# A change to a kernel

A Trainium2 kernel in raw Bass. Each change is traced through the code before it is run; then its result is given, and at the end why.

## The inputs

From the reference program:

~~~python
kernel_name = 'mk_xattn_seq_d2_seqx_r8_7bf2e2'
~~~

The reference program's inputs, by name, type and shape:

~~~text
x: float32 [4, 512, 160]
ctx_768: float32 [4, 77, 96]
L0_xattn_Wq: float32 [160, 160]
L0_xattn_Wk: float32 [96, 160]
L0_xattn_Wv: float32 [96, 160]
L0_xattn_Wq_ca: float32 [4, 160]
L0_xattn_Wk_ca: float32 [96, 160]
L0_xattn_Wv_ca: float32 [96, 160]
L0_xattn_Wout: float32 [160, 160]
L0_xattn_b_out: float32 [160]
L1_xattn_g1: float32 [160]
L1_xattn_be1: float32 [160]
L1_xattn_wq1: float32 [160, 1280]
L1_xattn_wk1: float32 [160, 1280]
L1_xattn_wv1: float32 [160, 1280]
L1_xattn_wo1: float32 [1280, 160]
L1_xattn_bo1: float32 [160]
L1_xattn_g2: float32 [160]
L1_xattn_be2: float32 [160]
L1_xattn_wq2: float32 [160, 1280]
L1_xattn_wk2: float32 [96, 1280]
L1_xattn_wv2: float32 [96, 1280]
L1_xattn_wo2: float32 [1280, 160]
L1_xattn_bo2: float32 [160]
L1_xattn_g3: float32 [160]
L1_xattn_be3: float32 [160]
L1_xattn_w_ff1: float32 [160, 1280]
L1_xattn_b_ff1: float32 [1280]
L1_xattn_w_ff2: float32 [640, 160]
L1_xattn_b_ff2: float32 [160]
~~~

## The kernel

This version passes the check below. Parts that the changes do not touch are left out, as marked.

~~~python
from contextlib import ExitStack
import numpy as np
import concourse.bass as bass
from concourse import mybir
F32 = mybir.dt.float32
F32R = mybir.dt.float32r
ALU = mybir.AluOpType
ACT = mybir.ActivationFunctionType
AX_X = mybir.AxisListType.X
B, S, D = 4, 512, 160
P = 128
QT = S // P
DT = D - P
# ... lines 14 to 20 left out
INNER = H1 * HD
# ... lines 22 to 29 left out
        self.sem = ctx.enter_context(nc.semaphore(name))
        self.per, self.credit, self.step = per, credit, step
    def at(self, b, k):
        return (b * self.per + (k + 1) + self.credit) * self.step
def over_batches(eng, body):
    for b in range(B):
        body(b, b < B - 1)
class NormStore:
    def __init__(self, ctx, nc, x):
# ... lines 39 to 44 left out
        self.hi, self.lo, self.tail = sb("y_hi", [P, S], F32R), sb("y_lo", [P, S], F32R), sb("y_tail", [3 * DT, S], F32R)
# ... lines 46 to 63 left out
class Norm:
    def __init__(self, store, i, gain, shift):
        self.before, self.gain, self.shift = i * B, gain, shift
        self.x, self.hat, self.full, self.full_tail = store.x, store.hat, store.full, store.full_tail
        self.hi, self.lo, self.tail, self.stats = store.hi, store.lo, store.tail, store.stats
# ... lines 69 to 73 left out
    def operands(self, b):
        return self.second if self.second and b % 2 else (self.hi, self.lo, self.tail)
# ... lines 76 to 95 left out
        pool.tensor_tensor(self.veps[:], self.moments[:, :, 1], self.eps[:], ALU.add).then_inc(self.s_veps.sem, 1)
        pool.wait_ge(self.s_veps.sem, self.s_veps.at(self.before + b, 0))
        pool.tensor_tensor(self.rstd[:], self.veps[:], self.half[:], ALU.pow).then_inc(self.s_rstd.sem, 1)
    def standardize(self, dve, b):
        dve.wait_ge(self.s_rstd.sem, self.s_rstd.at(self.before + b, 0))
        dve.wait_ge(self.s_turned.sem, self.s_turned.at(self.before + b, -1))
        for q in range(QT):
            dve.tensor_scalar(self.hat[:, q, :], self.x[:, bass.ds(b * QT + q, 1), :].rearrange("p a d -> p (a d)"),
                              self.moments[:, q, 0:1], self.rstd[:, q:q + 1], ALU.subtract, ALU.mult).then_inc(self.s_hat.sem, 1)
    def turn_main(self, pe, b, ident, bank, bank_free):
        pe.wait_ge(self.s_hat.sem, self.s_hat.at(self.before + b, QT - 1))
        bank_free()
        for q in range(QT):
            last = pe.transpose(bank[:, q * P:(q + 1) * P], self.hat[:, q, 0:P], ident[:])
        last.then_inc(self.s_turned.sem, 1)
    def turn_tail(self, pe, b, ident, bank, bank_free):
        bank_free()
        for q in range(QT):
            last = pe.transpose(bank[0:DT, q * P:(q + 1) * P], self.hat[:, q, P:D], ident[:])
        last.then_inc(self.s_turned.sem, 1)
    def turn(self, pe, b, ident, banks, bank_free):
        self.turn_main(pe, b, ident, banks[0], lambda: bank_free(0))
        self.turn_tail(pe, b, ident, banks[1], lambda: bank_free(1))
    def scale_main(self, act, b, bank):
        act.wait_ge(self.s_turned.sem, self.s_turned.at(self.before + b, 0))
        act.wait_ge(self.s_lo.sem, self.s_lo.at(self.before + b, -1))
        act.wait_ge(self.s_hi.sem, self.s_hi.at(self.before + b, -1))
        act.activation(self.full[:], bank, ACT.Identity, bias=self.shift[:, 0:1], scale=self.gain[:, 0:1]).then_inc(self.s_full.sem, 1)
    def scale_tail(self, act, b, bank):
        act.wait_ge(self.s_turned.sem, self.s_turned.at(self.before + b, 1))
        act.activation(self.full_tail[:], bank[0:DT, :], ACT.Identity, bias=self.shift[0:DT, 1:2], scale=self.gain[0:DT, 1:2]).then_inc(self.s_full.sem, 1)
    def scale(self, act, b, banks):
        self.scale_main(act, b, banks[0])
        self.scale_tail(act, b, banks[1])
    def round(self, act, b, operands_free):
        operands_free(act)
        hi, _, tail = self.operands(b)
        act.wait_ge(self.s_full.sem, self.s_full.at(self.before + b, 0))
        act.copy(hi[:], self.full[:]).then_inc(self.s_hi.sem, 1)
        act.wait_ge(self.s_full.sem, self.s_full.at(self.before + b, 1))
        act.copy(tail[0:DT, :], self.full_tail[:]).then_inc(self.s_hi.sem, 1)
        act.copy(tail[2 * DT:3 * DT, :], self.full_tail[:]).then_inc(self.s_hi.sem, 1)
    def scale_and_round(self, act, b, banks, operands_free):
        self.scale(act, b, banks)
        self.round(act, b, operands_free)
    def remainder(self, dve, b, operands_free):
        operands_free(dve)
        hi, lo, tail = self.operands(b)
        dve.wait_ge(self.s_hi.sem, self.s_hi.at(self.before + b, 0))
        dve.tensor_tensor(lo[:], self.full[:], hi[:].bitcast(F32), ALU.subtract).then_inc(self.s_lo.sem, 1)
        dve.wait_ge(self.s_hi.sem, self.s_hi.at(self.before + b, 1))
        dve.tensor_tensor(tail[DT:2 * DT, :], self.full_tail[:], tail[0:DT, :].bitcast(F32), ALU.subtract).then_inc(self.s_lo.sem, 1)
    def ready(self, pe, b):
        pe.wait_ge(self.s_hi.sem, self.s_hi.at(self.before + b, 2))
        pe.wait_ge(self.s_lo.sem, self.s_lo.at(self.before + b, 1))
    def project(self, pe, bank, w, c0, n=P):
        c = slice(c0, c0 + n)
        pe.matmul(bank, w.hi[:, c], self.hi[:], start=True, stop=False)
        pe.matmul(bank, w.hi[:, c], self.lo[:], start=False, stop=False)
        pe.matmul(bank, w.lo[:, c], self.hi[:], start=False, stop=False)
        return pe.matmul(bank, w.tail[:, c], self.tail[:], start=False, stop=True)
    def project_tokens(self, pe, bank, w, c0, q, n=P):
        c, t = slice(c0, c0 + n), slice(q * P, (q + 1) * P)
        pe.matmul(bank, self.hi[:, t], w.hi[:, c], start=True, stop=False)
        pe.matmul(bank, self.lo[:, t], w.hi[:, c], start=False, stop=False)
        pe.matmul(bank, self.hi[:, t], w.lo[:, c], start=False, stop=False)
        return pe.matmul(bank, self.tail[:, t], w.tail[:, c], start=False, stop=True)
class Overlaid:
    def __init__(self, main, tail):
        self.main, self.tail = main, tail
class Split:
    LOADS, ROUNDED, REST = 4, 2, 2
    def __init__(self, ctx, nc, name):
        sb = lambda n, s: ctx.enter_context(nc.sbuf_tensor(name + n, s, F32R))
        self.hi, self.lo, self.tail = sb("hi", [P, INNER]), sb("lo", [P, INNER]), sb("tail", [3 * DT, INNER])
    @staticmethod
    def load(sp, w, raw, loaded):
        sp.dma_start(raw.main[:, :], w[0:P, :]).then_inc(loaded, 16)
        for r in range(3):
            sp.dma_start(raw.tail[r * DT:(r + 1) * DT, :], w[P:D, :]).then_inc(loaded, 16)
# ... lines 176 to 185 stand in the diff
    LEAD = 2
    V_BUF = (0, 1, 2, 0, 1)
    V_BEFORE = (3 - 5, 4 - 5, 2 - 5, 0, 1)
    RING = 8
    LN_AT = 6
    TURN_MAIN, TURN_TAIL, ROUND_AT = 11, 13, 15
    Q, K, V = range(3)
    def over(step, b, j, n, more, *rest):
        if j < n:
            step(b, j, *rest)
        elif more:
            step(b + 1, j - n, *rest)
    with ExitStack() as ctx:
        sb = lambda n, s, d=F32: ctx.enter_context(nc.sbuf_tensor("sa_" + n, s, d))
        sig = lambda n, per, credit=0, step=1: Signal(ctx, nc, "sa_" + n, per, credit, step)
        q_parts = sb("q_parts", [P, 2, 2, S], F32R)
        k_parts = sb("k_parts", [P, 2, 2, S], F32R)
        v = sb("v", [P, 3, QT, 2 * P])
        probs = sb("probs", [P, 2, 2, QT, S])
        turned = sb("turned", [P, 2, 2, S])
        att = sb("att", [P, NPAIR, S])
        negmax = sb("negmax", [P, RING, 2])
        total = sb("total", [P, RING, 2])
        inverse = sb("inverse", [P, RING, 2])
        b_scores, b_turn, b_out, b_proj = [banks.pair(0), banks.pair(2)], banks[4:6], banks[6], banks[7]
        s_q = sig("q_projected", NPAIR, 2)
        s_k = sig("k_projected", NPAIR, 2)
        s_v = sig("v_projected", NPAIR, 2)
        s_qhi = sig("q_rounded", NPAIR)
        s_khi = sig("k_rounded", NPAIR)
        s_qlo = sig("q_rest", NPAIR, 2)
        s_klo = sig("k_rest", NPAIR, 2)
        s_vsb = sig("v_copied", NPAIR, 2)
        s_scores = sig("scores_made", NU, 2 * QT)
        s_max = sig("max_made", NU)
        s_exp = sig("exp_made", 2 * NU, 4)
        s_inv = sig("inverse_made", NU)
        s_norm = sig("probs_scaled", 2 * NU)
        s_noted = ctx.enter_context(nc.semaphore("sa_inverse_noted"))
        s_turn = sig("turned_made", 2 * NU, 4 * QT)
        s_evac = sig("turned_copied", NU, 2)
        s_evac_act = sig("turned_copied_act", NU, 2)
        s_pv = sig("pv_made", NU, 6 * QT)
        s_att = sig("att_copied", NPAIR, 1)
        s_o = sig("out_projected", 2, 2)
        s_bias = sig("bias_added", 1)
        s_x = sig("x_updated", 2, 2)
        def following(b, more):
            return (ln, b + 1, b + 1) if more else (next_ln, b + 1, 0)
        def wait_turned_copied(eng, b, u, e):
            s = s_evac_act if e == 1 else s_evac
            eng.wait_ge(s.sem, s.at(b, u))
        @block.tensor
        def _(pe):
            for s in (s_q, s_k, s_v, s_scores, s_turn, s_pv, s_o):
                pe.sem_inc(s.sem, s.credit)
            def project_q(b, j, bank=b_proj):
                ln.project(pe, bank, w_q, j * P).then_inc(s_q.sem, 1)
            def project_k(b, j, bank=b_proj):
                ln.project(pe, bank, w_k, j * P).then_inc(s_k.sem, 1)
            def project_v(b, j, bank=b_proj):
                for t in range(2):
                    last = ln.project_tokens(pe, bank[:, t * 2 * P:(t + 1) * 2 * P], w_v, j // 2 * 2 * P, j % 2 * 2 + t, 2 * P)
                last.then_inc(s_v.sem, 1)
            def next_q(b, j):
                if j == 0:
                    ln.ready(pe, b)
                pe.wait_ge(s_klo.sem, s_klo.at(b, j - 1))
                project_q(b, j)
            def next_v(b, j):
                pe.wait_ge(s_qlo.sem, s_qlo.at(b, j))
                project_v(b, j)
            def next_k(b, j):
                pe.wait_ge(s_vsb.sem, s_vsb.at(b, j))
                project_k(b, j)
            def scores(b, u):
                j, q = divmod(u, QT)
                if q == 0:
                    pe.wait_ge(s_qlo.sem, s_qlo.at(b, j))
                    pe.wait_ge(s_klo.sem, s_klo.at(b, j))
# ... lines 266 to 296 left out
            def project_out(q, first, end):
                for j in range(first, end):
# ... lines 299 to 352 left out
        def _(act):
            for s in (s_exp, s_att, s_evac_act):
                act.sem_inc(s.sem, s.credit)
            def operands_free(b):
                def wait(eng):
                    eng.wait_ge(s_k.sem, s_k.at(b, -1))
# ... lines 359 to 413 left out
        def _(dve):
            for s in (s_qlo, s_klo, s_vsb, s_evac, s_x):
                dve.sem_inc(s.sem, s.credit)
            def operands_free(b):
                def wait(eng):
                    eng.wait_ge(s_k.sem, s_k.at(b, -1))
                return wait
            def rest_q(b, j, bank=b_proj):
                dve.wait_ge(s_qhi.sem, s_qhi.at(b, j))
                dve.scalar_tensor_tensor(out=q_parts[:, j % 2, 1, :], in0=bank, scalar=SCALE1, in1=q_parts[:, j % 2, 0, :].bitcast(F32),
                                         op0=ALU.mult, op1=ALU.subtract).then_inc(s_qlo.sem, 1)
            def rest_k(b, j, bank=b_proj):
                dve.wait_ge(s_khi.sem, s_khi.at(b, j))
                dve.tensor_tensor(k_parts[:, j % 2, 1, :], bank, k_parts[:, j % 2, 0, :].bitcast(F32), ALU.subtract).then_inc(s_klo.sem, 1)
# ... lines 428 to 514 left out
        return lambda eng: eng.wait_ge(s_x.sem, s_x.at(B - 1, 1))
class Turns:
# ... lines 517 to 553 left out
    def wait_made(self, eng, item):
        eng.wait_ge(self.s_made, self.items.index(item) + 1)
    def copied(self, item):
        return self.s_dve if Turns.by_vector(item) else self.s_act
    def wait_copied(self, eng, item):
        same = [i for i in self.items if Turns.by_vector(i) == Turns.by_vector(item)]
        eng.wait_ge(self.copied(item), same.index(item) + 1)
def adapter(nc, t, x, ident, ctx_t, banks, splits, raws, later, last, next_ln):
    w = lambda n: t["L0_xattn_" + n]
    with ExitStack() as ctx:
# ... lines 564 to 602 left out
        columns = lambda c: slice(c * (INNER // B), (c + 1) * (INNER // B))
        chunks = {3 + n: divmod(n, B) for n in range(B * len(splits))}
# ... lines 605 to 609 left out
        s_ident, s_in, s_xrest, s_w, s_wq, s_wo, s_raw, s_later, s_last, s_ctx = (ctx.enter_context(nc.semaphore(f"ad_{n}_loaded")) for n in
            ("ident", "first_x", "other_x", "weights", "wq", "out_weights", "raw", "later", "last", "context"))
        s_zero = ctx.enter_context(nc.semaphore("ad_cleared"))
        s_zero_pad = ctx.enter_context(nc.semaphore("ad_pad_cleared"))
        s_rounded = sig("weights_rounded", 2)
        s_rest = sig("weights_rest", 2)
# ... lines 616 to 658 left out
        def _(sp):
# ... lines 660 to 679 left out
            for (weight, parts), raw in zip(splits, raws):
                parts.load(sp, weight, raw, s_raw)
            for tile, src in later:
                sp.dma_start(tile, src).then_inc(s_later, 16)
            sp.wait_ge(s_rest.sem, s_rest.at(len(chunks) - 1, 1))
# ... lines 685 to 876 left out
        def _(act):
# ... lines 878 to 946 left out
            for s in range(SLOTS):
# ... lines 948 to 967 left out
                if s in chunks:
                    i, c = chunks[s]
                    act.wait_ge(s_raw, 16 * Split.LOADS * len(splits))
                    splits[i][1].round(act, raws[i], columns(c), s_rounded.sem)
# ... lines 972 to 983 left out
                if s == NU + 1:
                    act.wait_ge(s_later, 16 * len(later))
                    next_ln.scale_and_round(act, 0, banks[0:2], lambda eng: None)
        @block.vector
        def _(dve):
# ... lines 989 to 1004 left out
            def max1(s):
                i = s % 2 * 2
                dve.wait_ge(s_s1.sem, s_s1.at(s, 0))
                dve.tensor_reduce(negmax1[:, i:i + 2], b_s1[0:CTX, :, :], AX_X, ALU.max, negate=True).then_inc(s_max1.sem, 1)
            def inverses1(s):
                i = s % 2 * 2
                dve.wait_ge(s_exp1.sem, s_exp1.at(s, 1))
                dve.reciprocal(inverse1[:, i:i + 2], total1[:, i:i + 2]).then_inc(s_inv1.sem, 1)
            def shift(u):
                s4 = b_small[:, :, 0:HG * SE].rearrange("p g (h k) -> p g h k", h=HG)
                m = top[:, u % 2, :].rearrange("p (g h) -> p g h", g=G)
                dve.wait_ge(s_s.sem, s_s.at(u, 0))
                dve.tensor_reduce(m, s4, AX_X, ALU.max).then_inc(s_max.sem, 1)
                dve.wait_ge(s_max.sem, s_max.at(u, 0))
                if u >= 2:
                    ring.wait_made(dve, ("probs", u - 2, 1))
                dve.tensor_tensor(probs[:, u % 2, :, :, :], s4, m.unsqueeze(3).broadcast_to([P, G, HG, SE]), ALU.subtract).then_inc(s_sub.sem, 1)
            def inverses(u):
                dve.wait_ge(s_exp.sem, s_exp.at(u, 0))
                dve.tensor_reduce(total[:, u % 2, :], probs[:, u % 2, :, :, :].rearrange("p g h k -> p (g h) k"), AX_X, ALU.add).then_inc(s_sum.sem, 1)
                dve.wait_ge(s_sum.sem, s_sum.at(u, 0))
                dve.reciprocal(inverse[:, u % 2, :], total[:, u % 2, :]).then_inc(s_inv.sem, 1)
            def copy_turned(u):
                item = ("probs", u, 1)
                ring.wait_made(dve, item)
                if u >= 2:
                    dve.wait_ge(s_pv.sem, s_pv.at(u - 2, 0))
                dve.tensor_copy(turned[:, u % 2, 1, :], ring.bank(banks, item)[0:SE, :]).then_inc(ring.s_dve, 1)
            def update(u):
                dve.wait_ge(s_o.sem, s_o.at(u, 0))
                if u % QT == 0:
                    dve.wait_ge(s_bias.sem, s_bias.at(u // QT, 0))
                dve.tensor_tensor(x[:, u, :], b_out[:, OUT:OUT + D], x[:, u, :], ALU.add).then_inc(s_x.sem, 1)
            s3 = b_token[0:CTX, 0:HT].rearrange("p (h k) -> p h k", h=H0)
            spread = lambda tile: tile[:].unsqueeze(2).broadcast_to([CTX, H0, NCA])
            def shift2(b):
                dve.wait_ge(s_s2.sem, s_s2.at(b, 0))
                dve.tensor_reduce(top2[:], s3, AX_X, ALU.max).then_inc(s_top2.sem, 1)
                dve.wait_ge(s_top2.sem, s_top2.at(b, 0))
                if b > 0:
                    ring.wait_made(dve, ("expanded", b - 1, 0))
                dve.tensor_tensor(probs2[:], s3, spread(top2), ALU.subtract).then_inc(s_sub2.sem, 1)
            def finish2(b):
                dve.wait_ge(s_exp2.sem, s_exp2.at(b, 0))
                dve.tensor_reduce(total2[:], probs2[:], AX_X, ALU.add).then_inc(s_sum2.sem, 1)
                dve.wait_ge(s_sum2.sem, s_sum2.at(b, 0))
                dve.reciprocal(inverse2[:], total2[:]).then_inc(s_inv2.sem, 1)
                dve.wait_ge(s_inv2.sem, s_inv2.at(b, 0))
                dve.tensor_tensor(probs2[:], probs2[:], spread(inverse2), ALU.mult).then_inc(s_norm2.sem, 1)
            pad_x(0)
            copy_x(0)
            dve.wait_ge(s_kp.sem, s_kp.at(0, 0))
            dve.tensor_copy(k_all[:], b_s1[:, :, 0:B * SK]).then_inc(s_ka.sem, 1)
            dve.wait_ge(s_w, 16 * N_W)
            for g in range(G):
                each = b_s1[:, g, B * SK:B * SK + B * NCA].rearrange("p (b t) -> p b t", b=B)
                dve.tensor_tensor(v2_t[:, g, :, :, :], each.unsqueeze(2).broadcast_to([P, B, H0, NCA]),
                                  own[:, g, :].unsqueeze(1).unsqueeze(3).broadcast_to([P, B, H0, NCA]), ALU.mult).then_inc(s_v2t.sem, 1)
            for s in range(SLOTS):
                b, k = divmod(s, QT)
                u = s - DELTA
                if k == 2 and 1 <= b <= B:
                    shift2(b - 1)
                if s == 1:
                    dve.wait_ge(s_xrest, 16)
                if k == 1 and b + 1 < B:
                    pad_x(b + 1)
                if s < NU:
                    max1(s)
                if k == 2 and 1 <= b <= B:
                    finish2(b - 1)
                if 0 <= u - 3 < NU:
                    update(u - 3)
                if 0 <= u < NU:
                    shift(u)
                if s < NU:
                    inverses1(s)
                if 0 <= u - 1 < NU:
                    copy_turned(u - 1)
                if 0 <= u < NU:
# ... lines 1085 to 1094 stand in the diff
                if s == NU - 1:
                    next_ln.standardize(dve, 0)
                if s == NU + 1:
                    next_ln.remainder(dve, 0, lambda eng: None)
        @block.gpsimd
        def _(pool):
            next_ln.start_gpsimd(pool)
            for tile in (wq_ca, wk, wk_ca, wv, wv_ca, wq, wo):
                pool.memset(tile[:], 0.0).then_inc(s_zero, 1)
            each = lambda ap: ap.unsqueeze(2)
            mask = own[:, 0, 0:HG]
            def spread_keys(b):
                if b >= 2:
                    pool.wait_ge(s_s.sem, s_s.at((b - 2) * QT + QT - 1, 0))
                pool.tensor_tensor(k_diag[:, b % 2, :, :, :], each(k_all[:, :, b * SE:(b + 1) * SE]).broadcast_to([P, G, HG, SE]),
                                   mask.unsqueeze(1).unsqueeze(3).broadcast_to([P, G, HG, SE]), ALU.mult).then_inc(s_kd.sem, 1)
            def add_bias(b):
                xb = x[:, b * QT:(b + 1) * QT, :]
                pool.wait_ge(s_pad.sem, s_pad.at(b, 0))
                pool.tensor_tensor(xb, xb, b_o[:].unsqueeze(1).broadcast_to([P, QT, D]), ALU.add).then_inc(s_bias.sem, 1)
            pool.wait_ge(s_w, 16 * N_W)
            pool.wait_ge(s_ka.sem, s_ka.at(0, 0))
            spread_keys(0)
            for b in range(B):
                c = B * SE + b * NCA
                pool.tensor_tensor(k2_diag[:, b, :, :, :], each(k_all[:, :, c:c + NCA]).broadcast_to([P, G, HG, NCA]),
                                   mask.unsqueeze(1).unsqueeze(3).broadcast_to([P, G, HG, NCA]), ALU.mult).then_inc(s_k2.sem, 1)
            for s in range(SLOTS):
                b, k = divmod(s, QT)
                u = s - DELTA
                if s < NU:
                    pool.wait_ge(s_inv1.sem, s_inv1.at(s, 0))
                    for e in range(2):
                        i = (2 * s + e) % 4
                        pool.tensor_scalar(probs1[:, i, :], probs1[:, i, :], inverse1[:, i:i + 1], 1.0, ALU.mult, ALU.mult).then_inc(s_norm1.sem, 1)
                if 0 <= u < NU:
# ... lines 1131 to 1136 stand in the diff
                    pool.wait_ge(s_wo, 16 * N_WO)
                if k == 3 and b < B:
                    add_bias(b)
                if s == NU - 2:
                    next_ln.deviations(pool, 0)
class Folded:
    WIDTH = 119
    STARTS = tuple(range(0, H1 * SK, WIDTH))
    TILES = len(STARTS)
    CHUNKS = 4
    CH = H1 // CHUNKS
    EVEN = CH * SK + 1
    def __init__(self, ctx, nc):
        sb = lambda n, s, d: ctx.enter_context(nc.sbuf_tensor("fold_" + n, s, d))
        self.hi, self.lo = (sb(n, [P, B, self.CHUNKS, self.EVEN], F32R) for n in ("hi", "lo"))
        self.tail = sb("tail", [3 * DT, B, self.CHUNKS, self.EVEN], F32R)
        self.values = sb("values", [self.WIDTH, B, self.TILES, D], F32)
    def rows(self, i):
        return min(self.WIDTH, H1 * SK - self.STARTS[i])
    def pair(self, tile, j):
        at = lambda h: h // self.CH * self.EVEN + h % self.CH * SK
        first, step = at(2 * j), at(2 * j + 1) - at(2 * j)
        both = tile.rearrange("p b c k -> p b (c k)")[:, :, first:first + 2 * step]
        return both.rearrange("p b (e k) -> p e b k", e=2)[:, :, :, 0:SK]
    def pieces(self, h):
        k, end = 0, h * SK
        while k < SK:
            i, p = divmod(h * SK + k, self.WIDTH)
            n = min(SK - k, self.WIDTH - p)
            yield i, p, k, n
            k += n
def crossattn(nc, block, x, x_ready, ident, ctx_t, ln, next_ln, wq_t, w_k, w_v, w_o, folded, bias_o, banks, next_w, next_parts, later):
    N = B * SK
    BUFS = 2
    LAG = 2
    NT = B * QT
    HH = H1 // 2
    CH = folded.CH
    RING = 3
    GROUPS = [list(range(i, min(i + QT, folded.TILES))) for i in range(0, folded.TILES, QT)]
    NG = len(GROUPS)
    STAT_STEP = 3
    TURN_AT, STATS_AT, HAT_AT = 0, 1, 2
    SPLITS = (3, 7, 11, 13)
    with ExitStack() as ctx:
        sb = lambda n, s, d=F32: ctx.enter_context(nc.sbuf_tensor("ca_" + n, s, d))
        sig = lambda n, per, credit=0, step=1: Signal(ctx, nc, "ca_" + n, per, credit, step)
        k_t = sb("k_t", [P, BUFS, N])
        v_t = sb("v_t", [P, BUFS, N])
        probs = sb("probs", [P, RING, 2, HH, SK])
        turned = sb("turned", [folded.WIDTH, folded.TILES, P])
        top, total, inverse = (sb(n, [P, RING, 2, HH]) for n in ("top", "total", "inverse"))
        ln.second = (sb("y_hi", [P, S], F32R), sb("y_lo", [P, S], F32R), sb("y_tail", [3 * DT, S], F32R))
        as_stage = lambda flat: flat[0:SK, 0:2 * B * D].rearrange("p (e b d) -> p e b d", e=2, b=B)
        stage = [as_stage(turned[:].rearrange("p i q -> p (i q)")),
                 as_stage(probs[:, RING - 1, :, :, :].rearrange("p a h k -> p (a h k)"))]
        raw = Overlaid(wq_t[:].rearrange("p j d -> p (j d)")[:, 0:INNER], w_k[:])
        b_main, b_tail, b_u, b_k, b_v = banks.pair(0), banks.pair(2), banks.pair(4), banks[6], banks[7]
        b_scores, b_turn, b_out = [banks.pair(0), banks.pair(2)], banks[4:6], banks[6:8]
        s_kp = sig("k_made", NPAIR)
        s_vp = sig("v_made", NPAIR)
        s_k = sig("k_copied", NPAIR, 1)
        s_v = sig("v_copied", NPAIR, 1)
        s_main = sig("main_made", NPAIR, 1)
        s_tail = sig("tail_made", NPAIR, 2)
        s_hi = sig("hi_made", 2 * NPAIR)
        s_lo = sig("lo_made", 2 * NPAIR, 2)
        s_u = sig("values_made", 2 * NPAIR, 4)
        s_u0 = sig("first_values_copied", NPAIR, 1)
        s_u1 = sig("last_values_copied", NPAIR, 1)
        s_placed = [ctx.enter_context(nc.semaphore(f"ca_values_placed{i}")) for i in range(BUFS)]
        s_even = ctx.enter_context(nc.semaphore("ca_last_columns_cleared"))
        moves = [sum(1 for e in range(2) for _ in folded.pieces(2 * j + e)) for j in range(NPAIR)]
        placed = lambda j: 16 * sum(moves[j % BUFS:j + 1:BUFS])
        s_scores = sig("scores_made", 2)
        s_max = sig("max_made", 2)
        s_sub = sig("shifted", 2, 2)
        s_exp = sig("exp_made", 2)
        s_sum = sig("sum_made", 2)
        s_inv = sig("inverse_made", 2)
# ... lines 1217 to 1223 left out
        s_raw, s_later = (ctx.enter_context(nc.semaphore(f"ca_{n}_loaded")) for n in ("raw", "later"))
        s_rounded = sig("next_rounded", Split.ROUNDED)
        s_rest = sig("next_rest", Split.REST)
        columns = lambda b: slice(b * (INNER // B), (b + 1) * (INNER // B))
# ... lines 1228 to 1233 left out
        for t in range(NT):
            normed = ["main", "tail"] if t % QT == TURN_AT else []
# ... lines 1236 to 1238 left out
        def wait_turn_bank(pe, t, what):
# ... lines 1240 to 1243 left out
            else:
                t0, before = turns_of[n]
                if before in ("main", "tail"):
                    norm, nb = following(t0 // QT)
                    pe.wait_ge(norm.s_full.sem, norm.s_full.at(norm.before + nb, 0 if before == "main" else 1))
                else:
                    pe.wait_ge(s_evac.sem, s_evac.at(t0, before))
        def operands_free(b):
            def wait(eng):
                if b >= 2:
                    eng.wait_ge(s_scores.sem, s_scores.at(QT * (b - 2) + QT - 1, 1))
            return wait
        @block.sync
        def _(sp):
# ... lines 1258 to 1264 left out
            next_parts.load(sp, next_w, raw, s_raw)
# ... lines 1266 to 1269 left out
        def _(pe):
# ... lines 1271 to 1278 left out
            def main(j):
# ... lines 1280 to 1284 left out
            def tail(j):
# ... lines 1286 to 1301 left out
            def scores(t, u):
# ... lines 1303 to 1311 left out
                for c in range(2):
                    w = lambda tile: tile[:, b, 2 * u + c, :]
                    bank = b_scores[u][:, c, 0:folded.EVEN]
                    pe.matmul(bank, y_hi[:, r], w(folded.hi), start=True, stop=False)
                    pe.matmul(bank, y_lo[:, r], w(folded.hi), start=False, stop=False)
                    pe.matmul(bank, y_hi[:, r], w(folded.lo), start=False, stop=False)
                    last = pe.matmul(bank, y_tail[:, r], w(folded.tail), start=False, stop=True)
# ... lines 1319 to 1342 left out
            for j in range(NPAIR):
                main(j)
                tail(j)
# ... lines 1346 to 1362 left out
            for t in range(NT):
# ... lines 1364 to 1367 left out
                if t % QT == TURN_AT:
                    norm, nb = following(t // QT)
                    norm.turn_main(pe, nb, ident, turn_bank(t, "main"), lambda: wait_turn_bank(pe, t, "main"))
                    norm.turn_tail(pe, nb, ident, turn_bank(t, "tail"), lambda: wait_turn_bank(pe, t, "tail"))
# ... lines 1372 to 1381 left out
        two = B // 2
        batches = (slice(0, two), slice(two, B))
        def copy_outputs(copy, eng, j, part, done):
            eng.wait_ge(s_u.sem, s_u.at(0, 2 * j + part))
            if j >= BUFS:
                eng.wait_ge(s_placed[j % BUFS], placed(j - BUFS))
            copy(stage[j % BUFS][:, :, batches[part], :].rearrange("p e b d -> p e (b d)"), b_u[0:SK, :, 0:two * D]).then_inc(done.sem, 1)
        @block.scalar
        def _(act):
# ... lines 1391 to 1410 left out
            for j in range(NPAIR):
                act.wait_ge(s_main.sem, s_main.at(0, j))
                act.copy(by_head(folded.hi[:], j), by_batch(b_main)).then_inc(s_hi.sem, 1)
                act.wait_ge(s_tail.sem, s_tail.at(0, j))
                act.copy(by_head(folded.tail[:], j), by_batch(b_tail[0:3 * DT])).then_inc(s_hi.sem, 1)
# ... lines 1416 to 1426 left out
            for t in range(NT):
# ... lines 1428 to 1432 left out
                if t % QT == TURN_AT:
                    norm, nb = following(b)
                    norm.scale_main(act, nb, turn_bank(t, "main"))
                    norm.scale_tail(act, nb, turn_bank(t, "tail"))
# ... lines 1437 to 1442 left out
                if t in SPLITS:
                    act.wait_ge(s_raw, 16 * Split.LOADS)
                    next_parts.round(act, raw, columns(SPLITS.index(t)), s_rounded.sem)
        @block.vector
        def _(dve):
# ... lines 1448 to 1450 left out
            low = slice(2 * DT, 3 * DT)
# ... lines 1452 to 1455 left out
            def shift(t, u):
# ... lines 1457 to 1465 left out
                dve.tensor_tensor(p, s4, m.unsqueeze(3).broadcast_to([P, 2, CH, SK]), ALU.subtract).then_inc(s_sub.sem, 1)
# ... lines 1467 to 1476 left out
            for j in range(NPAIR):
                dve.wait_ge(s_hi.sem, s_hi.at(0, 2 * j))
                dve.tensor_tensor(by_head(folded.lo[:], j), by_batch(b_main), by_head(folded.hi[:], j).bitcast(F32), ALU.subtract).then_inc(s_lo.sem, 1)
                dve.wait_ge(s_hi.sem, s_hi.at(0, 2 * j + 1))
                dve.tensor_tensor(by_head(folded.tail[low], j), by_batch(b_tail[low]), by_head(folded.tail[low], j).bitcast(F32),
                                  ALU.subtract).then_inc(s_lo.sem, 1)
# ... lines 1483 to 1498 left out
            for t in range(NT):
# ... lines 1500 to 1518 left out
                if t in SPLITS:
                    dve.wait_ge(s_rounded.sem, s_rounded.at(SPLITS.index(t), Split.ROUNDED - 1))
                    next_parts.rest(dve, raw, columns(SPLITS.index(t)), s_rest.sem)
            update(NT - 1)
        @block.gpsimd
        def _(pool):
            pool.wait_ge(s_kp.sem, s_kp.at(0, 0))
            for tile in (folded.hi, folded.lo, folded.tail):
# ... lines 1527 to 1552 left out
        return Handover(parts=lambda eng: (eng.wait_ge(s_rounded.sem, s_rounded.at(B - 1, Split.ROUNDED - 1)),
                                           eng.wait_ge(s_rest.sem, s_rest.at(B - 1, Split.REST - 1))),
                        loaded=lambda eng: eng.wait_ge(s_later, 16 * len(later)),
                        updated=lambda eng: eng.wait_ge(s_x.sem, s_x.at(NT - 1, 0)))
def feedfwd(nc, block, cross, x, ident, ln, w_1, b_1, w_2, bias_o, banks, out):
    with ExitStack() as ctx:
# ... lines 1559 to 1605 left out
        def _(act):
            act.sem_inc(s_gelu.sem, 1)
            def operands_free(b):
                return lambda eng: eng.wait_ge(s_a.sem, s_a.at(b, -1))
# ... lines 1610 to 1620 left out
        def _(dve):
            for s in (s_h, s_x):
                dve.sem_inc(s.sem, s.credit)
            def operands_free(b):
                return lambda eng: eng.wait_ge(s_a.sem, s_a.at(b, -1))
# ... lines 1626 to 1675 left out
def build(nc, t, out):
    w = lambda n: t["L1_xattn_" + n]
    with ExitStack() as ctx:
# ... lines 1679 to 1695 left out
        with ExitStack() as early:
            wa, wc = (Split(early, nc, f"w{c}_") for c in "ac")
            w_o1 = early.enter_context(nc.sbuf_tensor("w_o1", [P, NPAIR, D], F32))
# ... lines 1699 to 1703 left out
            tail = early.enter_context(nc.sbuf_tensor("raw_tail", [3 * DT, INNER], F32))
            raws = [Overlaid(main[:].rearrange("p j d -> p (j d)")[:, 0:INNER], rest[:]) for main, rest in ((wq_t, w_k2), (w_o2, w_v2), (w_o1, tail))]
            adapter(nc, t, x, ident, ctx_t, banks, [(w("wq1"), wa), (w("wk1"), wb), (w("wv1"), wc)], raws, later, last, ln1)
# ... lines 1707 to 1729 left out
~~~

## The check

Each version is built for the chip and then run in the instruction-level simulator with its race detector on. The run must end, and the outputs must be finite and agree with the reference within bounds. A version can fail by a data race, a semaphore race, a deadlock, NaN or inf, wrong values, a read of memory that it has not written, or a refusal by the build. The simulator fills memory that was never written with NaN and refuses most reads of bytes that still belong to an earlier tile. The race detector takes semaphore waits and drains, with what follows from them, as order. Queue order serves between TensorE's matmuls and transposes, except in the row-tile case below; on another engine it does not order a compute instruction's write after an earlier compute instruction's read, whatever the distance. It also counts as data races, when nothing orders them, two engines on one PSUM bank and 32-partition quadrant, reads included; two matmuls from different row tiles of one tiling mode into one bank and quadrant; and two Pool instructions in which different Q7 cores both read or both write the same 16 partitions, the cores being counted from each operand's start partition. A wait on an engine's compute instruction covers its earlier compute instructions. Most reads of SBUF or PSUM bytes last written under another tensor's name are refused, padding included.

## Change 1, to the kernel above

~~~diff
--- before.py
+++ after.py
@@ -176,10 +176,12 @@
     def round(self, act, raw, c, rounded):
         act.copy(self.hi[:, c], raw.main[:, c]).then_inc(rounded, 1)
         act.copy(self.tail[:, c], raw.tail[:, c]).then_inc(rounded, 1)
-    def rest(self, dve, raw, c, made):
+    def rest(self, eng, raw, c, made, first=0):
         low = slice(2 * DT, 3 * DT)
-        dve.tensor_tensor(self.lo[:, c], raw.main[:, c], self.hi[:, c].bitcast(F32), ALU.subtract).then_inc(made, 1)
-        dve.tensor_tensor(self.tail[low, c], raw.tail[low, c], self.tail[low, c].bitcast(F32), ALU.subtract).then_inc(made, 1)
+        eng.tensor_tensor(self.lo[:, c], raw.main[:, c], self.hi[:, c].bitcast(F32), ALU.subtract).then_inc(made, 1)
+        if first:
+            eng.wait_ge(made, first)
+        eng.tensor_tensor(self.tail[low, c], raw.tail[low, c], self.tail[low, c].bitcast(F32), ALU.subtract).then_inc(made, 1)
 def selfattn(nc, block, x, ident, ln, next_ln, w_q, w_k, w_v, w_o, bias_o, banks):
     NU = NPAIR * QT
     ND = NU // 2
@@ -1085,10 +1087,6 @@
                     inverses(u)
                 if k == 2 and b + 1 < B:
                     copy_x(b + 1)
-                if s in chunks:
-                    i, c = chunks[s]
-                    dve.wait_ge(s_rounded.sem, s_rounded.at(s - 3, 1))
-                    splits[i][1].rest(dve, raws[i], columns(c), s_rest.sem)
                 if s == NU - 2:
                     dve.wait_ge(s_x.sem, s_x.at(QT - 1, 0))
                     next_ln.statistics(dve, 0)
@@ -1131,6 +1129,11 @@
                     pr = probs[:, u % 2, :, :, :].rearrange("p g h k -> p (g h) k")
                     pool.wait_ge(s_inv.sem, s_inv.at(u, 0))
                     pool.tensor_tensor(pr, pr, inverse[:, u % 2, :].unsqueeze(2).broadcast_to([P, H0, SE]), ALU.mult).then_inc(s_norm.sem, 1)
+                if s in chunks:
+                    i, c = chunks[s]
+                    pool.wait_ge(s_rounded.sem, s_rounded.at(s - 3, 1))
+                    splits[i][1].rest(pool, raws[i], columns(c), s_rest.sem, s_rest.at(s - 3, 0))
+                    pool.wait_ge(s_rest.sem, s_rest.at(s - 3, 1))
                 if k == 2 and 1 <= b < B:
                     spread_keys(b)
                 if s == 3:
~~~

### Trace

1. The diff, in order.
 - `Split.rest`: `dve` becomes `eng`, a parameter `first=0` is added, and an optional `eng.wait_ge(made, first)` goes between the two subtractions. It touches `hi`, `lo`, `tail`, `raw.main`, `raw.tail`.
 - The adapter's DVE loop loses the chunk block: the wait on `s_rounded.at(s - 3, 1)` and both subtractions with their `s_rest` increments.
 - The adapter's Pool loop gains that block after the `probs` scaling and before `spread_keys`, with `first = s_rest.at(s - 3, 0)` and a trailing wait on `s_rest.at(s - 3, 1)`.

2. The other caller. The cross-attention stage keeps `next_parts.rest(dve, raw, columns(SPLITS.index(t)), s_rest.sem)`, so `first` is 0, `if first:` is false, and the same two DVE instructions come out. Closed.

3. Semaphore values. `s_rest = sig("weights_rest", 2)` has credit 0 and step 1, so `at(b, k) = 2b + k + 1`. `chunks` has keys 3 to 14, since `B * len(splits)` is 12.
 - s=3: wait `s_rounded` 2; first increment gives `s_rest` 1; wait 1; second gives 2; wait 2. `first` is 1, which is truthy.
 - s=8: wait `s_rounded` 12; increments to 11 and 12, waits 11 and 12.
 - s=14: wait `s_rounded` 24; increments to 23 and 24, waits 23 and 24.
 The sync queue's `s_rest.at(len(chunks) - 1, 1)` is 24 as well. Only Pool increments `s_rest` now, and each Pool increment is waited for before the next. No other increment can meet a wait.

4. Operands on Pool. All are SBUF tiles: `self.lo`, `self.hi`, `self.tail`, and `Overlaid` views of weight tiles. The rule that Pool cannot touch PSUM is not met. Elementwise `tensor_tensor` already runs there on fp32. The output is F32R with both inputs read as F32; the Trainium skill does not list F32R as barred on this engine, and this is a dtype conversion on output, not a DMA cast. The second instruction uses partitions 64 to 95 for output and both inputs, one start and 32 rows, inside tiles of 96 rows. `tail[low, c]` is both input and output element by element at the same address.

5. Do different Q7 cores meet on the same partitions? The first subtraction starts at 0, so partitions 64 to 95 belong to cores 4 and 5. Counted from start 64, the second gives those partitions to cores 0 and 1. The Trainium skill's GPSIMD page says that successive Pool instructions are no barrier between cores and that a completion semaphore wait is needed. Between the two stands `eng.wait_ge(made, first)`, which also covers earlier Pool instructions such as the start-0 scalings of `probs1` and `probs`. Afterwards `pool.wait_ge(s_rest.sem, s_rest.at(s - 3, 1))` precedes `spread_keys`, `add_bias`, `deviations` and the next slot. The first subtraction itself follows start-0 instructions with the same core mapping. Both sides close.

6. Reads after ACT's writes. `round` writes `hi[:, c]` and then all 96 rows of `tail[:, c]`, incrementing `rounded` each time. Pool waits 2(s-3)+2, the second increment, which covers both. ACT's following chunk uses other `columns(c)`: INNER/4-wide slices per `c`, and another split every four chunks. `raw` was loaded before ACT's `act.wait_ge(s_raw, 16 * Split.LOADS * len(splits))`, which reaches Pool through `s_rounded`. Nothing unwritten is read.

7. Overwriting of raw tiles. The sync queue waits `s_rest` 24 before its remaining work. That value now means Pool's last subtraction, preceded by every other Pool read and, through `s_rounded`, ACT's reads. DVE no longer reads the raw tiles through `rest`. Whether the loads behind that wait have destinations other DVE work still reads is in lines left out; the printed parts show the raw overlays as the reason for the wait.

8. Does DVE lose order it relied on? The removed wait told DVE that ACT had passed its rounding in slots 3 to 14.
 - `max1` rewrites `negmax1` two slots later; `inverses1(s-2)` already waited `s_exp1.at(s-2, 1)`, the end of ACT's use.
 - `shift(u)` rewrites `probs[:, u % 2]` after `ring.wait_made(dve, ("probs", u - 2, 1))`, and ACT's exponential of u-2 was waited for in `inverses`.
 - `inverse[:, u % 2]` was read by Pool at u-2. The ring wait stands behind PE's transposes, which need Pool's scaled result, and comes before `inverses(u)`.
 - `copy_turned` has its `s_pv` wait, `update` its `s_o` and `s_bias` waits, and `finish2` its own `s_exp2` wait.
 The ring of u-steps also goes on in slots 15 onwards, where the removed wait never existed, so the steady pattern stands on its own waits. `pad_x` and `copy_x` bodies are left out; `copy_x(1)` at slot 2 ran before any chunk.

9. Deadlock: Pool now stops in slot s until ACT has rounded in slot s. What does Pool issue later in that slot that ACT could need first?
 - `spread_keys(b)` at s = 4b+2 feeds scores from u = 4b. If those were needed in slot 4b+2 (DELTA of 2), the Pool scaling of u = 4b, which waits `s_inv`, would already precede its own keys and the old code would be stuck. So DELTA is at least 3 and u = 4b lies in a later slot.
 - `add_bias(b)` at s = 4b+3 is needed by `update(4b)` at slot 4b+DELTA+3, later still.
 - `deviations` at s=14 feeds `standardize` at s=15, past the last chunk.
 - At s=3, ACT waits for `s_raw`. A dependence of those loads on Pool's later slots would already block ACT's slot 4, which Pool's slot 4 needs.
 ACT's work before its rounding in slot s otherwise needs Pool's scalings of that slot at most, and these come before the new wait. ACT's lines 948 to 967 are left out, so an unusual early ACT dependence cannot be ruled out line by line, but none is shown. No cycle results.

10. Values. The same subtraction is computed: `raw.main - hi` and `raw.tail - tail` on rows 64 to 95, in the same columns. ACT writes row block 64 to 95 before Pool replaces it, once per chunk. All 12 chunks run, since Pool's loop covers slots 3 to 14 and the block is outside `if 0 <= u < NU`.

11. Weighing. The riskiest new access is the subtraction starting at partition 64, run by other Q7 cores than its neighbours. It is closed before by `eng.wait_ge(made, first)` and after by the wait on `s_rest.at(s - 3, 1)`. What remains is order once passed through DVE in lines left out. The forecast is that the version passes.

Verdict before the run: it passes the check (chance of passing: 84 in 100).

### Result

The version passed the check. It also gave the right result on a Trainium2 chip.

## Why change 1 passed

A near version failed with a data race:

~~~text
RaceCondition: Serialization hazard (Pool instruction with Q7 core 0 reading SBUF partitions 64-79 then Pool instruction with Q7 core 4 reading SBUF partitions 64-79): the earlier instruction is Pool instruction #29 and engine Pool is only synchronized with Pool instructions through #28 when the current instruction issues; two Q7 cores both reading, or both writing, the same 16 SBUF partitions at the same time can corrupt data and hang the Pool engine (seen on trn2 hardware). Make the Pool engine wait for the earlier instruction's completion before it issues the current one.
Earlier instruction:
[cut]
~~~

From that version to this one:

~~~diff
--- before.py
+++ after.py
@@ -1134,4 +1134,5 @@
                     pool.wait_ge(s_rounded.sem, s_rounded.at(s - 3, 1))
                     splits[i][1].rest(pool, raws[i], columns(c), s_rest.sem, s_rest.at(s - 3, 0))
+                    pool.wait_ge(s_rest.sem, s_rest.at(s - 3, 1))
                 if k == 2 and 1 <= b < B:
                     spread_keys(b)
~~~

Moving `rest` to Pool puts a `tensor_tensor` that starts at partition 64 between Pool instructions that start at 0. By the settled count from the operand's start, core 0 serves partitions 64-79 of the tail subtraction, while core 4 serves them in a start-0 instruction. The rule, which the message states, is that Pool must wait for the earlier instruction's completion before issuing the later one.

Two waits do that. Before the tail subtraction stands `eng.wait_ge(made, first)`, with `first` equal to `s_rest.at(s - 3, 0)`. After it stands `pool.wait_ge(s_rest.sem, s_rest.at(s - 3, 1))`.

The near version lacks only the second. Its message names core 0 reading partitions 64-79 and then core 4 reading them, with Pool synchronized only through #28 while the earlier instruction is #29. That order fits the tail subtraction followed by a start-0 Pool instruction. The later one is cut from the message; if the race is at s = 3, it is likely `add_bias(0)`, the next printed Pool compute instruction there: `spread_keys` does not run at s = 3, and the waits before `add_bias(0)` are on `s_wo` and `s_pad`, not on `s_rest`. The first pair is kept apart by the `first` wait in both versions.

The trace in hindsight. The forecast was right. Step 5 decided it: it found the change of core mapping at start 64 and closed it on both sides with the two `s_rest` waits; the near run confirms the second. Step 3's values recount correctly: 1 and 2, 11 and 12, 23 and 24, and 24 for the sync queue.

Step 9 rested partly on left-out ACT lines, and its "DELTA is at least 3" is an inference from a printed pattern, as DELTA's value is not printed. Step 7 and step 8 also leaned on left-out sync and DVE lines. Step 4's F32R output on Pool was left to the skill's silence. The pass and the chip run settle these doubts for this kernel.

To carry over. When a `tensor_tensor` with operands starting at a nonzero partition is moved to Pool, check that Pool waits for completion both before it and after it, wherever its neighbours start at another partition and cover the same 16 partitions.
